# A change to a kernel

A Trainium2 kernel in raw Bass. Each change is traced through the code before it is run; then its result is given, and at the end why.

## The inputs

From the reference program:

~~~python
kernel_name = 'mk_gnn_preln_d4_gnn_r8_d1b5dc'
~~~

The reference program's inputs, by name, type and shape:

~~~text
x: float32 [384, 1024]
src: int32 [6144]
dst: int32 [6144]
edge_type_5: int32 [6144]
edge_type_8: int32 [6144]
edge_weight: float32 [6144]
L0_gnn_edge_type_weights: float32 [4]
L0_gnn_wq: float32 [1024, 1024]
L0_gnn_bq: float32 [1024]
L0_gnn_wk: float32 [1024, 1024]
L0_gnn_bk: float32 [1024]
L0_gnn_wv: float32 [1024, 1024]
L0_gnn_bv: float32 [1024]
L0_gnn_wiq: float32 [1024, 1024]
L0_gnn_biq: float32 [1024]
L0_gnn_wik: float32 [1024, 1024]
L0_gnn_bik: float32 [1024]
L0_gnn_wiv: float32 [1024, 1024]
L0_gnn_biv: float32 [1024]
L0_gnn_wo: float32 [1024, 1024]
L0_gnn_bo: float32 [1024]
L1_gnn_weight: float32 [8, 1024, 1024]
L1_gnn_root: float32 [1024, 1024]
L1_gnn_bias: float32 [1024]
L1_gnn_w_gate: float32 [2048, 1024]
L1_gnn_b_gate: float32 [1024]
L2_gnn_W_self0: float32 [1024, 1024]
L2_gnn_W_neigh0: float32 [1024, 1024]
L2_gnn_b0: float32 [1024]
L2_gnn_W_self1: float32 [1024, 1024]
L2_gnn_W_neigh1: float32 [1024, 1024]
L2_gnn_b1: float32 [1024]
L3_gnn_bias: float32 [1024]
~~~

## The kernel

This version passes the check below. Parts that the changes do not touch are left out, as marked.

~~~python
from contextlib import ExitStack
import concourse.bass as bass
from concourse import mybir
ALU = mybir.AluOpType
ACT = mybir.ActivationFunctionType
AX = mybir.AxisListType
F32 = mybir.dt.float32
F32R = mybir.dt.float32r
I32 = mybir.dt.int32
P = 128
RING = 4
EPS = 1e-5
MASKED = -1e30
def need(eng, sem, value):
    if not (isinstance(value, int) and value <= 0):
        eng.wait_ge(sem, value)
# ... lines 17 to 23 left out
def build(nc, x, src, dst, et5, et8, ew, etw, wq, bq, wk, bk, wv, bv, wiq, biq, wik, bik, wiv, biv,
          wo, bo, rel_w, root, bias1, w_gate, b_gate, w_self0, w_neigh0, b0, w_self1, w_neigh1, b1,
          bias3, out):
    N, D = x.shape
    E = src.shape[0]
    R = rel_w.shape[0]
    H = 16
    DH = D // H
    NT = N // P
    KT = D // P
    EC = E // P
    HALF = D // 2
# ... lines 36 to 42 left out
    with ctx:
        def sb(name, shape, dt, scope=ctx):
            return scope.enter_context(nc.sbuf_tensor(name, shape, dt))
        def sem(name):
            return ctx.enter_context(nc.semaphore(name))
        xres = sb("xres", [P, NT, D], F32)
        ident = sb("ident", [P, P], F32)
        ones_r = sb("ones_r", [P, P], F32R)
        total_r = sb("total_r", [P, NT, N], F32R)
        mask = sb("mask", [P, NT, N], F32)
        with ExitStack() as scope:
            sc_more = sb("sc_more", [P, 2, NT, N], F32, scope)
        rel_r = sb("rel_r", [P, 2, NT, N], F32R)
# ... lines 56 to 74 left out
        mv = sb("mv", [P, NT, 2], F32)
        std = sb("std", [P, NT, 1], F32)
        rstd = sb("rstd", [P, NT, 1], F32)
        shift = sb("shift", [P, NT, 1], F32)
# ... lines 79 to 85 left out
        whi_row = [w[:, :, :].rearrange("p k n -> p (k n)") for w in whi]
        wlo_row = [w[:, :, :].rearrange("p k n -> p (k n)") for w in wlo]
# ... lines 88 to 90 left out
            h0 = sb("h0", [P, NT, D], F32, scope)
# ... lines 92 to 113 left out
        with ExitStack() as scope:
            h = sb("h", [P, NT, D], F32, scope)
            h_row = [sb(f"h_row_{s}", [P, NT, D], F32R, scope) for s in ("hi", "lo")]
# ... lines 117 to 123 stand in the diff
        tanh_u = rows_b[:, :, :].rearrange("p r c -> p (r c)").rearrange("p (t d) -> p t d", t=NT)
        u_t = [a[:, :, :].rearrange("p t d -> p (t d)").rearrange("p (k n) -> p k n", k=KT)
# ... lines 126 to 132 left out
        ps = ctx.enter_context(nc.psum_tensor("ps", [P, 8, 512], F32))
        names = """x_in edges_in etw_in bcol_in brow_in out_stored
# ... lines 135 to 144 left out
            probs_turned pt_hi pt_lo pv_done spread_made spread_read pair_made pair_hi pair_lo last_lo
            y_evacuated y_turned y_added
# ... lines 147 to 153 stand in the diff
        mask_scattered = [sem(f"mask_scattered{q}") for q in range(GROUP)]
        counts_added = [sem(f"counts_added{q}") for q in range(GROUP)]
        weights_added = [sem(f"weights_added{q}") for q in range(GROUP)]
        rel_in = [sem(f"rel_in{i}") for i in range(2)]
# ... lines 158 to 160 left out
        T_ROOT = 7 * KT
        T_REL = T_ROOT + KT
        T_GX = T_REL + R * KT
        T_GU = T_GX + KT
        T_S0 = T_GU + KT
        T_N0 = T_S0 + KT
        T_S1 = T_N0 + KT
        T_N1 = T_S1 + KT
        T_END = T_N1 + KT
        W_CREDIT = RING
# ... lines 171 to 181 stand in the diff
            return (g * (KT // RING) + (j // RING + 1)) * 16 + (PIECES - 1) * 16 * (T_WO // RING)
# ... lines 183 to 187 left out
        def others(c):
            g = c // GROUP % (CHUNKS // GROUP)
            return slice(GROUP * P * g, GROUP * P * (g + 1)), slice(P * (GROUP - 1 - c % GROUP),
# ... lines 191 to 196 stand in the diff
        @block.sync
        def _(sp_):
            x_rows = x.rearrange("(t p) d -> p t d", p=P)
            for nt in range(NT):
                sp_.dma_start(xres[:, nt, :], x_rows[:, nt, :]).then_inc(x_part[nt], 16)
# ... lines 202 to 301 left out
            load(T_GX, lambda i: w_gate[bass.ds(i * P + D, P), :], KT // RING)
            load(T_GU, rows(w_gate), KT // RING)
            landed(sp_, weights_added, EC)
# ... lines 305 to 318 stand in the diff
            def turn_edges():
                pe.wait_ge(S["edge_rows"], 1)
                for f in range(4):
                    mm = pe.transpose(ps[:, 0, EC * f:EC * f + EC], e_row[:, f, :], ident[0:EC, 0:EC])
                mm.then_inc(S["edges_turned"], 1)
            def turn(y, source, f):
                need(pe, S["turn_lo"], y - 1)
# ... lines 326 to 331 stand in the diff
                if j >= 2:
                    pe.wait_ge(S["w_lo"], g * KT + (j - 1))
                for k in range(KT):
                    mm = pe.transpose(ps[:, 4 - 2 * (j % 2) + k // 4, P * (k % 4):P * (k % 4) + P],
                                      raw[j % RING][:, P * k:P * k + P], ident[:, :])
                mm.then_inc(S["weight_turned"], 1)
            def column_tile(g, j, a, ready=None):
                pe.wait_ge(S["w_lo"], g * KT + (j + 1))
                i = 0
                for k in range(KT):
                    if ready:
                        ready(k)
                    for stationary, moving in ((whi, 0), (whi, 1), (wlo, 0)):
                        mm = pe.matmul(ps[:, j % 2, 0:N], stationary[j % RING][:, k, :],
# ... lines 346 to 488 left out
            def row_tile(t, slot, stationary, k, nt, first=False, last=False):
                for a, weight in ((0, whi_row), (0, wlo_row), (1, whi_row)):
                    for f in range(2):
                        mm = pe.matmul(ps[:, 2 * nt + f, :], stationary[a][:, k, P * nt:P * nt + P],
                                       weight[slot][:, HALF * f:HALF * f + HALF],
                                       start=first and a == 0 and weight is whi_row,
                                       stop=last and a == 1, skip_group_check=True)
                return mm
            def row_block(t, slot, stationary, k, first=False, bank_free=None):
                pe.wait_ge(S["w_lo"], t + 1)
                for nt in range(NT):
                    if bank_free:
                        bank_free(nt)
                    mm = row_tile(t, slot, stationary, k, nt, first)
                mm.then_inc(S["w_used"], 1)
            def last_two_blocks(t, one, two, two_ready):
                pe.wait_ge(S["w_lo"], t + 2)
                row_tile(t, (KT - 2) % RING, *one, 0)
                row_tile(t, (KT - 2) % RING, *one, 1)
                two_ready()
                for nt in range(NT):
                    if nt == NT - 1:
                        mm = row_tile(t, (KT - 2) % RING, *one, nt)
# ... lines 512 to 522 stand in the diff
                if k:
                    pe.wait_ge(S["agg_read"], q * (KT + 1) + k)
                i = 0
                for s in range(NT):
                    for a in range(2):
                        mm = pe.matmul(ps[:, 7 - k % 2, 0:N], h_row[a][:, s, P * k:P * k + P],
                                       edges[:, s, :], start=i == 0, stop=i == 2 * NT - 1)
                        i += 1
                mm.then_inc(S["agg_ready"], 1)
            def aggregated(q, k):
                pe.wait_ge(S["mean_hi"], q * KT + (k + 1))
# ... lines 534 to 551 stand in the diff
                        sum_edges(q, edges, k + 1)
                    elif not last:
                        start_relation(q + 1, following, ready,
                                       lambda: pe.wait_ge(S["agg_read"], (q + 1) * (KT + 1)))
# ... lines 556 to 581 stand in the diff
                         counts_in(pair * 2 + 2, 0))
            relation(R - 2, T_REL + (R - 2) * KT, slots[0], False, slots[1], counts_in(R - 1, 1))
            relation(R - 1, T_REL + (R - 1) * KT, slots[1], True)
            pe.wait_ge(S["agg_read"], R * (KT + 1))
            for k in range(KT):
# ... lines 587 to 618 stand in the diff
                act.dma_start(e_in[:, f, :], field.rearrange("(c p) -> c p", p=P)).then_inc(S["edges_in"], 16)
# ... lines 620 to 622 left out
            def norm_std(n, nt):
                act.wait_ge(S["var_ready"], NT * n + nt + 1)
                act.activation(std[:, nt, :], mv[:, nt, 1:2], ACT.Sqrt, bias=epsc[:, 0:1]).then_inc(S["std_ready"], 1)
            def norm_relu(n, nt, target, parts):
                act.wait_ge(S["shift_ready"], NT * n + nt + 1)
                for part in parts:
                    act.activation(target[:, nt, part], xres[:, nt, part], ACT.Relu, bias=shift[:, nt, :],
                                   scale=rstd[:, nt, :]).then_inc(S["h_ready"], 1)
# ... lines 631 to 649 stand in the diff
                               xres[:, nt, :].rearrange("p (b f i) -> p b f i", f=KT, b=4)[:, :, k0:k1],
                               ACT.Relu, bias=shift[:, nt, :], scale=rstd[:, nt, :]).then_inc(S["h_ready"], 1)
# ... lines 652 to 656 left out
            HALVES = [slice(0, HALF), slice(HALF, D)]
# ... lines 658 to 673 left out
            def row_high_at(t):
                row_high(t, t % RING, use_of_slot(t // KT, t % KT))
# ... lines 676 to 785 left out
            def row_parts(n):
                for nt in range(NT):
                    act.wait_ge(S["h_ready"], H_ALL[n + 1])
                    if n == 1:
                        act.wait_ge(S["w_used"], T_S0 + W_CREDIT)
                    if n == 2:
                        act.wait_ge(S["agg_ready"], (KT + 1) * (R + 1))
# ... lines 793 to 806 stand in the diff
                    if isinstance(t0, int):
                        if t0 + k + 2 < T_END:
                            row_high_at(t0 + k + 2)
                    else:
                        row_high(t0 + (k + 2), (k + 2) % RING, use_of_slot(q + T_REL // KT, k + 2))
                    if k < KT - 1:
                        act.wait_ge(S["w_used"], t0 + (k + W_CREDIT))
                        mean_high(q, k + 1)
# ... lines 815 to 822 stand in the diff
            relation(R - 1, T_REL + (R - 1) * KT, True)
            for k in range(KT):
                row_high_at(T_GX + k + 2)
                turned_high(Y_U + k, u_t[0][:, k, :])
                if k == 0:
                    bias_row(b_gate, "u_ready", 2 * NT)
# ... lines 829 to 856 stand in the diff
            dve.sem_inc(S["w_used"], W_CREDIT)
# ... lines 858 to 862 left out
            def half_stats(nt, f):
                dve.bn_stats(stats[:, nt, f, :], xres[:, nt, HALF * f:HALF * f + HALF]).then_inc(S["half_stats_made"], 1)
            def var_of(n, nt):
                dve.wait_ge(S["half_stats_made"], 2 * NT * n + (NT + nt + 1 if n == 1 else 2 * nt + 2))
                dve.bn_aggr(mv[:, nt, :], stats[:, nt, :, :].rearrange("p a b -> p (a b)")).then_inc(S["var_ready"], 1)
            def norm_stats(n, nt):
                half_stats(nt, 0)
                half_stats(nt, 1)
                var_of(n, nt)
# ... lines 872 to 885 stand in the diff
            for nt in range(NT):
# ... lines 887 to 902 left out
            def meet(n):
# ... lines 904 to 908 left out
                cols, later = others(c)
# ... lines 910 to 914 left out
                    dve.sem_inc(S["rows_free"], 1)
# ... lines 916 to 921 stand in the diff
                dve.transpose(wt[j % 2], raw[j % RING][:, :]).then_inc(S["tile_turned"], 1)
            def tile_low(g, j):
                dve.wait_ge(S["w_hi"], g * KT + (j + 1))
                dve.tensor_tensor(wlo[j % RING][:, :, :].rearrange("p f (c o) -> p f c o", c=4), wt_tiles[j % 2],
                                  whi[j % RING][:, :, :].bitcast(F32).rearrange("p f (c o) -> p f c o", c=4),
                                  ALU.subtract).then_inc(S["w_lo"], 1)
# ... lines 928 to 965 left out
            def row_low(t, slot):
                dve.wait_ge(S["w_hi"], t + 1)
                dve.tensor_tensor(wlo_row[slot], raw[slot][:, :], whi_row[slot].bitcast(F32), ALU.subtract)\
                   .then_inc(S["w_lo"], 1)
# ... lines 970 to 1067 left out
            for j in range(KT):
# ... lines 1069 to 1074 left out
                if 4 < j:
                    dve.wait_ge(S["y_added"], KT // 2)
                    half_stats(j - 5, 0)
            add_y(KT - 1)
            dve.wait_ge(S["y_added"], KT)
# ... lines 1080 to 1098 stand in the diff
                c = r * CHUNKS + j
                if j == 0:
# ... lines 1101 to 1104 left out
                cols, _ = others(j)
# ... lines 1106 to 1111 left out
            def relation(q, t0, last, i=None):
                for k in range(KT):
                    if not isinstance(t0, int) or t0 + k + 2 < T_END:
                        row_low(t0 + (k + 2), (k + 2) % RING)
                    if k < KT - 1:
                        read_sums(q, k + 1)
                    if i is not None and k < CHUNKS:
                        sum_weights(q, i, k)
# ... lines 1120 to 1145 stand in the diff
                        dve.tensor_tensor(target[:, nt, half], ps[:, 2 * nt + f, :], brow[:, half], ALU.add)\
                           .then_inc(S[done], 1)
            dve.wait_ge(S["brow_in"], 16)
            add_bias(0, T_GX - 1, u, "u_ready")
# ... lines 1150 to 1206 stand in the diff
                dve.tensor_tensor(u[:, nt, 0:N], u[:, nt, 0:N], ps[:, nt, 0:N], ALU.add).then_inc(S["out_done"], 1)
        @block.gpsimd
        def _(pool):
            link = Chain(pool, S["pool_chain"])
            pool.memset(ident[:, :], 0.0).then_inc(S["ident_made"], 1)
# ... lines 1212 to 1284 left out
            def row_parts(n):
                for nt in range(NT):
                    pool.wait_ge(S["row_hi"], NT * n + nt + 1)
                    pool.tensor_tensor(h_row[1][:, nt, :], h[:, nt, :], h_row[0][:, nt, :].bitcast(F32), ALU.subtract)\
# ... lines 1289 to 1295 stand in the diff
                    pool.wait_ge(S["total_made"], r * NT + nt + 1)
                else:
                    pool.wait_ge(S["total_made"], NT)
                pool.wait_ge(rel_in[r % 2], 16 * (r // 2 + 1))
                pool.tensor_tensor(total_r[:, nt, :], total_r[:, nt, :].bitcast(F32),
                                   rel_r[:, r % 2, nt, :].bitcast(F32), ALU.add).then_inc(S["total_made"], 1)
            def add_weights(c):
# ... lines 1303 to 1306 left out
                    landed(pool, weights_added, c)
# ... lines 1308 to 1314 stand in the diff
            mean_low(0, 0)
            for r in range(R):
                for k in range(KT):
                    if r < R - 1 or k < KT - 1:
                        mean_low(r, k + 1)
                    if k < NT:
# ... lines 1321 to 1326 stand in the diff
            for nt in range(NT):
# ... lines 1328 to 1330 left out
                pool.tensor_tensor(xres[:, nt, :], xres[:, nt, :], h[:, nt, :], ALU.add).then_inc(S["gate_sum"], 1)
# ... lines 1332 to 1343 left out
                pool.tensor_tensor(u[:, nt, :], xres[:, nt, :], brow[:, :], ALU.add).then_inc(S["out_based"], 1)
# ... lines 1345 to 1366 left out
~~~

## The check

Each version is built for the chip and then run in the instruction-level simulator with its race detector on. The run must end, and the outputs must be finite and agree with the reference within bounds. A version can fail by a data race, a semaphore race, a deadlock, NaN or inf, wrong values, a read of memory that it has not written, or a refusal by the build. The simulator fills memory that was never written with NaN and refuses most reads of bytes that still belong to an earlier tile. The race detector takes semaphore waits and drains, with what follows from them, as order. Queue order serves between TensorE's matmuls and transposes, except in the row-tile case below; on another engine it does not order a compute instruction's write after an earlier compute instruction's read, whatever the distance. It also counts as data races, when nothing orders them, two engines on one PSUM bank and 32-partition quadrant, reads included; two matmuls from different row tiles of one tiling mode into one bank and quadrant; and two Pool instructions in which different Q7 cores both read or both write the same 16 partitions, the cores being counted from each operand's start partition. A wait on an engine's compute instruction covers its earlier compute instructions. Most reads of SBUF or PSUM bytes last written under another tensor's name are refused, padding included.

## Change 1, to the kernel above

~~~diff
--- before.py
+++ after.py
@@ -117,7 +117,7 @@
             h_t = [sb(f"h_t_{s}", [P, KT, N], F32R, scope) for s in ("hi", "lo")]
             mean_f = sb("mean_f", [P, 2, N], F32, scope)
             mean = [sb(f"mean_{s}", [P, 2, N], F32R, scope) for s in ("hi", "lo")]
-            cnt = sb("cnt", [P, N], F32, scope)
+            planes = sb("planes", [P, N], F32R, scope)
             inv = sb("inv", [P, N], F32, scope)
             u = sb("u", [P, NT, D], F32, scope)
             w3 = [sb(f"w3_{s}", [P, NT, N], F32R, scope) for s in ("hi", "lo")]
@@ -147,7 +147,7 @@
             row_hi row_lo agg_ready agg_read mean_hi mean_lo
             u_ready u_tanh gate_sum gate_product x_gated
             mid_ready x_based x_done w3_hi w3_lo out_based out_psum out_done
-            vec_chain pool_chain sum_ready inv_made held_vec held_pool""".split()
+            vec_chain pool_chain sum_ready half_ready planes_made inv_made held_vec held_pool""".split()
         S = {n: sem(n) for n in names}
         raw_in = [sem(f"raw_in{i}") for i in range(RING)]
         rows_in = [sem(f"rows_in{i}") for i in range(RING)]
@@ -171,11 +171,12 @@
         O_CREDIT = 2
         S_CREDIT = 2
         PAIR_AFTER = (17, 19, 21, 25, 27, 29)
-        Y_H1, Y_U, Y_H2, Y_MID, Y_H3 = (KT * n for n in range(5))
+        FIRST = KT // 2
+        TURNS = NT + KT - FIRST
+        Y_H1, Y_U, Y_H2, Y_MID, Y_H3 = 0, TURNS, TURNS + KT, 2 * TURNS + KT, 3 * TURNS + KT
         START = ((0, 0, KT), (1, 0, KT), (2, 0, KT // 2), (2, KT // 2, KT))
         def start_block(nt, k0, k1):
             return ps[:, 2 + 2 * nt + k0 // 4:2 + 2 * nt + k1 // 4, :].rearrange("p b (k n) -> p (b k) n", n=P)
-        H_FIRST = (3, 7, 13, 21, 25)
         H_ALL = (4, 10, 16, 22, 25)
         KEY, REL_KEY, KEY_T, TYPE = range(4)
         def use_of_slot(g, j):
@@ -191,6 +192,14 @@
                                                                     P * (2 * GROUP - 1 - c % GROUP))
         def score_bank(pair, nt):
             return 2 * (nt % 2) if pair else 4 - 2 * (nt % 2)
+        def place_of_mean(q, k):
+            return k % 3 if isinstance(q, int) and q >= R else k % 2
+        def sums_of(q, k):
+            i = place_of_mean(q, k)
+            return mean_f[:, i, :] if i < 2 else sc_more[:, 0, 0, :]
+        def mean_of(q, k, a):
+            i = place_of_mean(q, k)
+            return mean[a][:, i:i + 1, :] if i < 2 else rel_r[:, 0, 1 + a:2 + a, :]
         def hold(eng):
             eng.sem_inc(S["held_vec"] if eng is nc.vector else S["held_pool"], 1)
         block = ctx.enter_context(nc.Block())
@@ -305,14 +314,12 @@
             sp_.dma_start(mask[:, :, :], plane(weight_d, 0)).then_inc(S["weight_in"], 16)
             for t0, w in ((T_S0, w_self0), (T_N0, w_neigh0), (T_S1, w_self1), (T_N1, w_neigh1)):
                 load(t0, rows(w), KT // RING)
-            for nt in range(NT):
-                sp_.wait_ge(S["out_based"], nt + 1)
-                sp_.dma_start(out.rearrange("(t p) d -> p t d", p=P)[:, nt, N:D],
-                              u[:, nt, N:D]).then_inc(S["out_stored"], 16)
-            for nt in range(NT):
-                sp_.wait_ge(S["out_done"], nt + 1)
-                sp_.dma_start(out.rearrange("(t p) d -> p t d", p=P)[:, nt, 0:N],
-                              u[:, nt, 0:N]).then_inc(S["out_stored"], 16)
+            out_rows = out.rearrange("(t p) d -> p t d", p=P)
+            for signal, nt, cols in (("out_based", 0, slice(N, D)), ("out_based", 1, slice(N, D)),
+                                     ("out_done", 0, slice(0, N)), ("out_based", 2, slice(N, D)),
+                                     ("out_done", 1, slice(0, N)), ("out_done", 2, slice(0, N))):
+                sp_.wait_ge(S[signal], nt + 1)
+                sp_.dma_start(out_rows[:, nt, cols], u[:, nt, cols]).then_inc(S["out_stored"], 16)
             sp_.wait_ge(S["out_stored"], 16 * 2 * NT)
         @block.tensor
         def _(pe):
@@ -326,6 +333,12 @@
                 for nt in range(NT):
                     mm = pe.transpose(ps[:, 6 + y % 2, P * nt:P * nt + P],
                                       source[:, nt, P * f:P * f + P], ident[:, :])
+                mm.then_inc(S["turned"], 1)
+            def turn_tile(y, source, nt, blocks=FIRST):
+                need(pe, S["turn_lo"], y - 1)
+                for k in range(blocks):
+                    mm = pe.transpose(ps[:, 6 + y % 2, P * k:P * k + P],
+                                      source[:, nt, P * k:P * k + P], ident[:, :])
                 mm.then_inc(S["turned"], 1)
             def turn_weight(g, j):
                 pe.wait_ge(raw_in[j % RING], use_of_slot(g, j))
@@ -512,11 +525,36 @@
                         mm.then_inc(S["w_used"], 1)
                     mm = row_tile(t + 1, (KT - 1) % RING, *two, nt, last=True)
                     mm.then_inc(S["sum_ready" if nt < NT - 1 else "w_used"], 1)
+            def node_by_node(t, blocks, between, halves=False):
+                for nt in range(NT):
+                    if halves and nt == NT - 1:
+                        for f in range(2):
+                            for t_k, stationary, k, ready in blocks:
+                                for a, weight in ((0, whi_row), (0, wlo_row), (1, whi_row)):
+                                    mm = pe.matmul(ps[:, 2 * nt + f, :], stationary[a][:, k, P * nt:P * nt + P],
+                                                   weight[t_k % RING][:, HALF * f:HALF * f + HALF], start=False,
+                                                   stop=t_k == t + len(blocks) - 1 and a == 1, skip_group_check=True)
+                                if f:
+                                    mm.then_inc(S["w_used"], 1)
+                            if f == 0:
+                                mm.then_inc(S["half_ready"], 1)
+                                between(nt, 0)
+                        return
+                    for n, (t_k, stationary, k, ready) in enumerate(blocks):
+                        if nt == 0:
+                            pe.wait_ge(S["w_lo"], t_k + 1)
+                            ready()
+                        mm = row_tile(t_k, t_k % RING, stationary, k, nt, last=n == len(blocks) - 1)
+                        if nt == NT - 1:
+                            mm.then_inc(S["w_used"], 1)
+                            between(nt, n)
+                    if nt < NT - 1:
+                        mm.then_inc(S["sum_ready"], 1)
             def start_relation(q, edges, ready, a6):
                 a6()
                 ready()
-                for s in range(NT):
-                    mm = pe.matmul(ps[:, 6, 0:N], ones_r[:, :], edges[:, s, :], start=s == 0, stop=s == NT - 1)
+                pe.wait_ge(S["planes_made"], R + 1 if isinstance(q, int) and q > R else q + 1)
+                mm = pe.matmul(ps[:, 6, 0:N], ones_r[:, :], planes[:, :], start=True, stop=True)
                 mm.then_inc(S["agg_ready"], 1)
                 sum_edges(q, edges, 0)
             def sum_edges(q, edges, k):
@@ -534,18 +572,37 @@
                 pe.wait_ge(S["mean_lo"], q * KT + (k + 2))
             def counts_in(r, i):
                 return lambda: pe.wait_ge(rel_in[i], 16 * (r // 2 + 1) if isinstance(r, int) else r * 8 + 16 - 8 * i)
-            def own_product(t0, y0, source, q, edges, ready, first_free=None):
-                for k in range(KT):
-                    if k == 2:
-                        pe.wait_ge(S["h_ready"], H_ALL[max(q - R + 1, 0) + 1])
+            def own_product(t0, y0, source, q, edges, ready, ahead):
+                h0 = H_ALL[max(q - R + 1, 0)]
+                rest = y0 + NT - FIRST
+                units = {(0, -1): 0, (1, -1): 1, (2, -1): 2}
+                if ahead:
+                    units = {(0, 1): 1, (1, 2): 2} if ahead == 1 else {(0, 1): 2}
+                def unit(nt):
+                    pe.wait_ge(S["h_ready"], h0 + nt + 1)
+                    turn_tile(y0 + nt, source, nt)
+                for nt in range(NT):
+                    if (nt, -1) in units:
+                        unit(units[nt, -1])
+                    pe.wait_ge(S["turn_lo"], y0 + nt + 1)
+                    for k in range(FIRST):
+                        pe.wait_ge(S["w_lo"], t0 + k + 1)
+                        mm = row_tile(t0 + k, k % RING, h_t, k, nt, first=k == 0)
+                        if nt == NT - 1:
+                            mm.then_inc(S["w_used"], 1)
+                        if (nt, k) in units:
+                            unit(units[nt, k])
+                        if nt == NT - 1 and k % 2 == 0:
+                            pe.wait_ge(S["h_ready"], H_ALL[max(q - R + 1, 0) + 1])
+                            turn(rest + FIRST + k // 2, source, FIRST + k // 2)
+                for k in range(FIRST, KT):
                     if k == KT - 1:
                         pe.wait_ge(S["row_lo"], (q - R + 1) * NT + NT if q >= R else NT)
-                        start_relation(q, edges, ready, lambda: pe.wait_ge(S["turn_lo"], y0 + KT))
-                    pe.wait_ge(S["turn_lo"], y0 + k + 1)
-                    row_block(t0 + k, k % RING, h_t, k, first=k == 0,
-                              bank_free=first_free if k == 0 else None)
+                        start_relation(q, edges, ready, lambda: pe.wait_ge(S["turn_lo"], rest + KT))
+                    pe.wait_ge(S["turn_lo"], rest + k + 1)
+                    row_block(t0 + k, k % RING, h_t, k)
                     if k + 2 < KT:
-                        turn(y0 + k + 2, source, k + 2)
+                        turn(rest + k + 2, source, k + 2)
             def relation(q, t0, edges, last, following=None, ready=None):
                 for k in range(KT):
                     if k < KT - 1:
@@ -556,26 +613,25 @@
                     if not last or k < KT - 1:
                         aggregated(q, k)
                     if not last or k < KT - 2:
-                        row_block(t0 + k, k % RING, [m_pair(k, a) for a in range(2)], 0)
+                        row_block(t0 + k, k % RING, [mean_of(q, k, a) for a in range(2)], 0)
                 if last:
-                    last_two_blocks(t0 + KT - 2, *[([m_pair(k, a) for a in range(2)], 0)
+                    last_two_blocks(t0 + KT - 2, *[([mean_of(q, k, a) for a in range(2)], 0)
                                                    for k in (KT - 2, KT - 1)],
                                     lambda: aggregated(q, KT - 1))
-            def m_pair(k, a):
-                return mean[a][:, k % 2:k % 2 + 1, :]
-            def begin(q):
-                y0 = (Y_H1, Y_H2, Y_MID)[q]
-                pe.wait_ge(S["h_ready"], H_FIRST[q + 1])
-                if q == 0:
-                    pe.wait_ge(S["y_added"], KT)
-                else:
-                    pe.wait_ge(S["agg_read"], (KT + 1) * (R + q - 1))
-                turn(y0, h, 0)
-                turn(y0 + 1, h, 1)
-                return y0
-            y0 = begin(0)
+            def last_relation(q, t0, edges, between, halves=False):
+                def block(k):
+                    return t0 + k, [mean_of(q, k, a) for a in range(2)], 0, lambda: aggregated(q, k)
+                for k in range(KT - 3):
+                    sum_edges(q, edges, k + 1)
+                    if k == KT - 4:
+                        sum_edges(q, edges, k + 2)
+                    aggregated(q, k)
+                    row_block(t0 + k, k % RING, [mean_of(q, k, a) for a in range(2)], 0)
+                sum_edges(q, edges, KT - 1)
+                node_by_node(t0 + KT - 3, [block(k) for k in range(KT - 3, KT)], between, halves)
             slots = [rel_r[:, i, :, :] for i in range(2)]
-            own_product(T_ROOT, y0, h, 0, slots[0], counts_in(0, 0))
+            pe.wait_ge(S["y_added"], KT)
+            own_product(T_ROOT, Y_H1, h, 0, slots[0], counts_in(0, 0), 0)
             with pe.Fori(0, R // 2 - 1) as pair:
                 relation(pair * 2, T_REL + pair * 2 * KT, slots[0], False, slots[1], counts_in(pair * 2 + 1, 1))
                 relation(pair * 2 + 1, T_REL + pair * 2 * KT + KT, slots[1], False, slots[0],
@@ -587,32 +643,44 @@
                 row_block(T_GX + k, k % RING, h_t, k, first=k == 0,
                           bank_free=(lambda nt: pe.wait_ge(S["u_ready"], 2 * nt + 2)) if k == 0 else None)
                 turn(Y_U + k, u, k)
-            for k in range(KT):
+            for k in range(FIRST):
                 pe.wait_ge(S["turn_lo"], Y_U + k + 1)
-                if k < KT - 2:
-                    row_block(T_GU + k, k % RING, u_t, k)
-            last_two_blocks(T_GU + KT - 2, (u_t, KT - 2), (u_t, KT - 1), lambda: None)
-            y0 = begin(1)
+                row_block(T_GU + k, k % RING, u_t, k)
+            def first_of(q, y0, at):
+                def between(nt, n):
+                    if (nt, n) in at:
+                        if at[nt, n] == 0:
+                            pe.wait_ge(S["agg_read"], (KT + 1) * (R + q - 1))
+                        pe.wait_ge(S["h_ready"], H_ALL[q] + at[nt, n] + 1)
+                        turn_tile(y0 + at[nt, n], h, at[nt, n])
+                return between
+            def turned_u(k):
+                return lambda: pe.wait_ge(S["turn_lo"], Y_U + k + 1)
+            node_by_node(T_GU + FIRST, [(T_GU + k, u_t, k, turned_u(k)) for k in range(FIRST, KT)],
+                         first_of(1, Y_H2, {(NT - 1, 1): 0}))
             pe.wait_ge(S["total_made"], NT * (R + 1))
-            own_product(T_S0, y0, h, R, total_r, lambda: None)
-            relation(R, T_N0, total_r, True)
-            y0 = begin(2)
-            own_product(T_S1, y0, h, R + 1, total_r, lambda: None)
-            relation(R + 1, T_N1, total_r, True)
-            pe.wait_ge(S["h_ready"], H_ALL[4])
-            pe.wait_ge(S["agg_read"], (KT + 1) * (R + 2))
-            for f in range(NT):
-                turn(Y_H3 + f, h, f)
-            pe.wait_ge(S["turn_lo"], Y_H3 + NT)
+            own_product(T_S0, Y_H2, h, R, total_r, lambda: None, 1)
+            last_relation(R, T_N0, total_r, first_of(2, Y_MID, {(NT - 1, 0): 0, (NT - 1, 1): 1}))
+            own_product(T_S1, Y_MID, h, R + 1, total_r, lambda: None, 2)
+            def first_turned(nt, n):
+                pe.wait_ge(S["agg_read"], (KT + 1) * (R + 2))
+                pe.wait_ge(S["h_ready"], H_ALL[3] + 1)
+                turn_tile(Y_H3, h, 0, NT)
+            last_relation(R + 1, T_N1, total_r, first_turned, True)
+            pe.wait_ge(S["h_ready"], H_ALL[3] + 2)
+            turn_tile(Y_H3 + 1, h, 1, NT)
             pe.wait_ge(S["w3_lo"], 1)
             for nt in range(NT):
-                i = 0
-                for k in range(NT):
-                    for a, w in ((0, 0), (0, 1), (1, 0)):
+                for a, w in ((0, 0), (0, 1), (1, 0)):
+                    if w == 0:
+                        pe.wait_ge(S["turn_lo" if a else "turn_hi"], Y_H3 + nt + 1)
+                    for k in range(NT):
                         mm = pe.matmul(ps[:, nt, 0:N], h_t[a][:, k, P * nt:P * nt + P], w3[w][:, k, :],
-                                       start=i == 0, stop=i == 3 * NT - 1)
-                        i += 1
+                                       start=k == 0 and a == w, stop=k == NT - 1 and a == 1)
                 mm.then_inc(S["out_psum"], 1)
+                if nt == 0:
+                    pe.wait_ge(S["h_ready"], H_ALL[3] + 3)
+                    turn_tile(Y_H3 + 2, h, 2, NT)
         @block.scalar
         def _(act):
             for f, field in enumerate((src, dst, et8, et5)):
@@ -631,19 +699,11 @@
             def turned_high(y, target):
                 act.wait_ge(S["turned"], y + 1)
                 act.activation(target, ps[:, 6 + y % 2, 0:N], ACT.Copy).then_inc(S["turn_hi"], 1)
-            def layer_norm(n, target, parts, y0=None):
-                norm_std(n, 0)
-                norm_relu(n, 0, target, parts[:1])
-                norm_std(n, 1)
-                norm_std(n, 2)
-                for nt in range(1, NT):
-                    norm_relu(n, nt, target, parts[:1])
-                if len(parts) > 1:
-                    norm_relu(n, 0, target, parts[1:])
-                    turned_high(y0, h_t[0][:, 0, :])
-                    norm_relu(n, 1, target, parts[1:])
-                    turned_high(y0 + 1, h_t[0][:, 1, :])
-                    norm_relu(n, 2, target, parts[1:])
+            def tile_turned_high(y, nt, blocks=FIRST):
+                act.wait_ge(S["turned"], y + 1)
+                act.activation(h_t[0][:, 0:blocks, P * nt:P * nt + P],
+                               ps[:, 6 + y % 2, 0:P * blocks].rearrange("p (k n) -> p k n", n=P), ACT.Copy)\
+                   .then_inc(S["turn_hi"], 1)
             def norm_relu_0(nt, k0, k1):
                 act.wait_ge(S["shift_ready"], nt + 1)
                 act.activation(h0[:, nt, :].rearrange("p (f b i) -> p b f i", f=KT, b=4)[:, :, k0:k1],
@@ -793,14 +853,16 @@
                     act.activation(h_row[0][:, nt, :], h[:, nt, :], ACT.Copy).then_inc(S["row_hi"], 1)
             def mean_high(q, k):
                 act.wait_ge(S["agg_read"], q * (KT + 1) + (k + 2))
-                act.activation(mean[0][:, k % 2, :], mean_f[:, k % 2, :], ACT.Copy).then_inc(S["mean_hi"], 1)
+                act.activation(mean_of(q, k, 0)[:, 0, :], sums_of(q, k), ACT.Copy).then_inc(S["mean_hi"], 1)
             def own_product(n, t0, q):
-                for k in range(KT):
-                    row_high_at(t0 + k + 2)
-                    if k + 2 < KT:
-                        turned_high((Y_H1, Y_H2, Y_MID)[n] + k + 2, h_t[0][:, k + 2, :])
-                    if k == 1:
+                rest = (Y_H1, Y_H2, Y_MID)[n] + NT - FIRST
+                for k in range(FIRST, KT):
+                    turned_high(rest + k, h_t[0][:, k, :])
+                    row_high_at(t0 + k)
+                    if k == FIRST + 1:
                         row_parts(n)
+                row_high_at(t0 + KT)
+                row_high_at(t0 + KT + 1)
                 mean_high(q, 0)
             def relation(q, t0, last, more=True):
                 for k in range(KT):
@@ -815,8 +877,29 @@
                 if not last:
                     act.wait_ge(S["w_used"], t0 + (KT - 1 + W_CREDIT))
                     mean_high(q + 1, 0)
+            def last_relation(q, t0, more):
+                for k in range(KT - 1):
+                    if k < KT - 2:
+                        row_high_at(t0 + k + 2)
+                    act.wait_ge(S["w_used"], t0 + (k - 1 + W_CREDIT))
+                    mean_high(q, k + 1)
+                if more:
+                    row_high_at(t0 + KT)
             bias_row(bias1, "y_turned", KT)
-            layer_norm(1, h, HALVES, Y_H1)
+            FIRST_HALF, SECOND_HALF = HALVES[:1], HALVES[1:]
+            norm_std(1, 0)
+            norm_relu(1, 0, h, FIRST_HALF)
+            norm_std(1, 1)
+            norm_std(1, 2)
+            tile_turned_high(Y_H1, 0)
+            norm_relu(1, 1, h, FIRST_HALF)
+            tile_turned_high(Y_H1 + 1, 1)
+            norm_relu(1, 2, h, FIRST_HALF)
+            row_high_at(T_ROOT + 2)
+            tile_turned_high(Y_H1 + 2, 2)
+            row_high_at(T_ROOT + 3)
+            for nt in range(NT):
+                norm_relu(1, nt, h, SECOND_HALF)
             own_product(0, T_ROOT, 0)
             with act.Fori(0, R - 1) as r:
                 relation(r, T_REL + r * KT, False)
@@ -829,28 +912,57 @@
                     act.wait_ge(S["weight_sums"], EC + S_CREDIT)
                 elif k <= NT:
                     act.activation(tanh_u[:, k - 1, :], u[:, k - 1, :], ACT.Tanh).then_inc(S["u_tanh"], 1)
-            for k in range(KT):
+            for k in range(KT - 2):
                 row_high_at(T_GU + k + 2)
             bias_row(b0, "gate_sum", NT)
-            layer_norm(2, h, HALVES, Y_H2)
+            norm_std(2, 0)
+            norm_relu(2, 0, h, FIRST_HALF)
+            row_high_at(T_S0)
+            row_high_at(T_S0 + 1)
+            tile_turned_high(Y_H2, 0)
+            row_high_at(T_S0 + 2)
+            norm_std(2, 1)
+            row_high_at(T_S0 + 3)
+            norm_relu(2, 1, h, FIRST_HALF)
+            tile_turned_high(Y_H2 + 1, 1)
+            norm_std(2, 2)
+            norm_relu(2, 2, h, FIRST_HALF)
+            tile_turned_high(Y_H2 + 2, 2)
+            for nt in range(NT):
+                norm_relu(2, nt, h, SECOND_HALF)
             own_product(1, T_S0, R)
-            relation(R, T_N0, True)
+            last_relation(R, T_N0, True)
+            def mid_relu(nt, f):
+                half = HALVES[f]
+                act.wait_ge(S["mid_ready"], 2 * nt + f + 1)
+                act.activation(h[:, nt, half], h[:, nt, half], ACT.Relu).then_inc(S["h_ready"], 1)
+            mid_relu(0, 0)
+            mid_relu(1, 0)
+            tile_turned_high(Y_MID, 0)
+            row_high_at(T_S1 + 1)
+            row_high_at(T_S1 + 2)
+            tile_turned_high(Y_MID + 1, 1)
+            mid_relu(2, 0)
+            row_high_at(T_S1 + 3)
+            tile_turned_high(Y_MID + 2, 2)
             for nt in range(NT):
-                for f in range(2):
-                    half = slice(HALF * f, HALF * f + HALF)
-                    act.wait_ge(S["mid_ready"], 2 * nt + f + 1)
-                    act.activation(h[:, nt, half], h[:, nt, half], ACT.Relu).then_inc(S["h_ready"], 1)
+                mid_relu(nt, 1)
             bias_row(b1, "mid_ready", 2 * NT)
-            turned_high(Y_MID, h_t[0][:, 0, :])
-            turned_high(Y_MID + 1, h_t[0][:, 1, :])
             own_product(2, T_S1, R + 1)
             act.wait_ge(S["weight_in"], 16)
             act.activation(w3[0][:, :, :], mask[:, :, :], ACT.Copy).then_inc(S["w3_hi"], 1)
-            relation(R + 1, T_N1, True)
+            last_relation(R + 1, T_N1, False)
             bias_row(bias3, "x_based", NT)
-            layer_norm(3, h, [slice(0, N)])
-            for f in range(NT):
-                turned_high(Y_H3 + f, h_t[0][:, f, :])
+            FIRST_THIRD = [slice(0, N)]
+            norm_std(3, 0)
+            norm_relu(3, 0, h, FIRST_THIRD)
+            norm_std(3, 1)
+            norm_relu(3, 1, h, FIRST_THIRD)
+            tile_turned_high(Y_H3, 0, NT)
+            tile_turned_high(Y_H3 + 1, 1, NT)
+            norm_std(3, 2)
+            norm_relu(3, 2, h, FIRST_THIRD)
+            tile_turned_high(Y_H3 + 2, 2, NT)
         @block.vector
         def _(dve):
             link = Chain(dve, S["vec_chain"])
@@ -872,14 +984,8 @@
             def norm_shift(n, nt):
                 dve.wait_ge(S["std_ready"], NT * n + nt + 1)
                 link(dve.reciprocal(rstd[:, nt, :], std[:, nt, :]))
-                dve.scalar_tensor_tensor(shift[:, nt, :], mv[:, nt, 0:1], -1.0, rstd[:, nt, :], ALU.mult, ALU.mult)\
+                dve.tensor_scalar(shift[:, nt, :], mv[:, nt, 0:1], rstd[:, nt, :], -1.0, ALU.mult, ALU.mult)\
                    .then_inc(S["shift_ready"], 1)
-            def layer_norm(n, complete):
-                complete(0, lambda: None)
-                complete(1, lambda: norm_shift(n, 0))
-                complete(2, lambda: None)
-                norm_shift(n, 1)
-                norm_shift(n, 2)
             def start_stats(nt):
                 dve.wait_ge(x_part[nt], 16)
                 norm_stats(0, nt)
@@ -916,6 +1022,12 @@
             def turned_low(y, target, hi):
                 dve.wait_ge(S["turn_hi"], y + 1)
                 dve.tensor_tensor(target, ps[:, 6 + y % 2, 0:N], hi.bitcast(F32), ALU.subtract).then_inc(S["turn_lo"], 1)
+            def tile_turned_low(y, nt, blocks=FIRST):
+                dve.wait_ge(S["turn_hi"], y + 1)
+                cols = slice(P * nt, P * nt + P)
+                dve.tensor_tensor(h_t[1][:, 0:blocks, cols],
+                                  ps[:, 6 + y % 2, 0:P * blocks].rearrange("p (k n) -> p k n", n=P),
+                                  h_t[0][:, 0:blocks, cols].bitcast(F32), ALU.subtract).then_inc(S["turn_lo"], 1)
             def turn_tile(g, j):
                 need(dve, S["w_lo"], g * KT + (j - 1))
                 dve.wait_ge(raw_in[j % RING], use_in_pieces(g, j))
@@ -1080,19 +1192,24 @@
             def read_sums(q, k):
                 dve.wait_ge(S["agg_ready"], q * (KT + 1) + (k + 2))
                 need(dve, S["mean_lo"], q * KT + k)
-                dve.tensor_tensor(mean_f[:, k % 2, :], ps[:, 7 - k % 2, 0:N], inv[:, :], ALU.mult)\
+                dve.tensor_tensor(sums_of(q, k), ps[:, 7 - k % 2, 0:N], inv[:, :], ALU.mult)\
                    .then_inc(S["agg_read"], 1)
             def read_counts(q):
                 dve.wait_ge(S["agg_ready"], q * (KT + 1) + 1)
-                dve.tensor_scalar(cnt[:, :], ps[:, 6, 0:N], 1.0, None, ALU.max).then_inc(S["agg_read"], 1)
+                need(dve, S["agg_read"], q * (KT + 1))
+                dve.tensor_scalar(inv[:, :], ps[:, 6, 0:N], 1.0, None, ALU.max).then_inc(S["agg_read"], 1)
                 dve.wait_ge(S["agg_read"], q * (KT + 1) + 1)
-                dve.reciprocal(inv[:, :], cnt[:, :]).then_inc(S["inv_made"], 1)
+                dve.reciprocal(inv[:, :], inv[:, :]).then_inc(S["inv_made"], 1)
                 dve.wait_ge(S["inv_made"], q + 1)
+            def low_at(t):
+                row_low(t, t % RING)
             def own_product(n, t0, q):
-                for k in range(KT):
-                    row_low(t0 + k + 2, (k + 2) % RING)
-                    if k + 2 < KT:
-                        turned_low((Y_H1, Y_H2, Y_MID)[n] + k + 2, h_t[1][:, k + 2, :], h_t[0][:, k + 2, :])
+                rest = (Y_H1, Y_H2, Y_MID)[n] + NT - FIRST
+                for k in range(FIRST, KT):
+                    turned_low(rest + k, h_t[1][:, k, :], h_t[0][:, k, :])
+                    low_at(t0 + k)
+                low_at(t0 + KT)
+                low_at(t0 + KT + 1)
                 read_counts(q)
                 read_sums(q, 0)
             def sum_weights(r, i, j):
@@ -1120,26 +1237,40 @@
                 if not last:
                     read_counts(q + 1)
                     read_sums(q + 1, 0)
+            def last_relation(q, t0, more):
+                for k in range(KT - 1):
+                    if k < KT - 2:
+                        low_at(t0 + k + 2)
+                    read_sums(q, k + 1)
+                if more:
+                    low_at(t0 + KT)
             def sum_of(n, t_last, nt):
                 if nt < NT - 1:
                     dve.wait_ge(S["sum_ready"], (NT - 1) * n + nt + 1)
                 else:
                     dve.wait_ge(S["w_used"], t_last + 1 + W_CREDIT)
-            def second_half(nt, meanwhile):
-                half_stats(nt, 1)
-                meanwhile()
-                var_of(1, nt)
-            layer_norm(1, second_half)
-            turned_low(Y_H1, h_t[1][:, 0, :], h_t[0][:, 0, :])
-            turned_low(Y_H1 + 1, h_t[1][:, 1, :], h_t[0][:, 1, :])
+            half_stats(0, 1)
+            var_of(1, 0)
+            half_stats(1, 1)
+            norm_shift(1, 0)
+            var_of(1, 1)
+            half_stats(2, 1)
+            var_of(1, 2)
+            norm_shift(1, 1)
+            norm_shift(1, 2)
+            tile_turned_low(Y_H1, 0)
+            tile_turned_low(Y_H1 + 1, 1)
+            low_at(T_ROOT + 2)
+            tile_turned_low(Y_H1 + 2, 2)
+            low_at(T_ROOT + 3)
             own_product(0, T_ROOT, 0)
             with dve.Fori(0, R // 2 - 1) as pair:
                 relation(pair * 2, T_REL + pair * 2 * KT, False, 0)
                 relation(pair * 2 + 1, T_REL + pair * 2 * KT + KT, False, 1)
             relation(R - 2, T_REL + (R - 2) * KT, False, 0)
             relation(R - 1, T_REL + (R - 1) * KT, True, 1)
-            def add_bias(n, t_last, target, done):
-                for nt in range(NT):
+            def add_bias(n, t_last, target, done, tiles=range(NT)):
+                for nt in tiles:
                     sum_of(n, t_last, nt)
                     for f in range(2):
                         half = slice(HALF * f, HALF * f + HALF)
@@ -1150,57 +1281,88 @@
             for k in range(KT):
                 row_low(T_GX + k + 2, (k + 2) % RING)
                 turned_low(Y_U + k, u_t[1][:, k, :], u_t[0][:, k, :])
-            for k in range(KT):
-                row_low(T_GU + k + 2, (k + 2) % RING)
-            def gated(nt):
+            for k in range(KT - 2):
+                low_at(T_GU + k + 2)
+            def gate_of(nt):
                 sum_of(1, T_S0 - 1, nt)
                 dve.wait_ge(S["gate_sum"], nt + 1)
                 for f in range(2):
                     half = slice(HALF * f, HALF * f + HALF)
                     dve.tensor_tensor(h[:, nt, half], ps[:, 2 * nt + f, :], tanh_u[:, nt, half], ALU.mult)\
                        .then_inc(S["gate_product"], 1)
+            def add_gated(nt):
                 for f in range(2):
                     half = slice(HALF * f, HALF * f + HALF)
                     dve.wait_ge(S["gate_product"], 2 * nt + f + 1)
                     dve.tensor_tensor(xres[:, nt, half], xres[:, nt, half], h[:, nt, half], ALU.add)\
                        .then_inc(S["x_gated"], 1)
-            def gated_stats(nt, meanwhile):
+            def gated_stats(nt):
                 for f in range(2):
                     dve.wait_ge(S["x_gated"], 2 * nt + f + 1)
                     half_stats(nt, f)
-                meanwhile()
                 var_of(2, nt)
-            for nt in range(NT):
-                gated(nt)
-            layer_norm(2, gated_stats)
-            turned_low(Y_H2, h_t[1][:, 0, :], h_t[0][:, 0, :])
-            turned_low(Y_H2 + 1, h_t[1][:, 1, :], h_t[0][:, 1, :])
+            gate_of(0)
+            add_gated(0)
+            gated_stats(0)
+            norm_shift(2, 0)
+            gate_of(1)
+            add_gated(1)
+            low_at(T_S0)
+            tile_turned_low(Y_H2, 0)
+            gated_stats(1)
+            low_at(T_S0 + 1)
+            norm_shift(2, 1)
+            low_at(T_S0 + 2)
+            low_at(T_S0 + 3)
+            gate_of(2)
+            tile_turned_low(Y_H2 + 1, 1)
+            add_gated(2)
+            gated_stats(2)
+            norm_shift(2, 2)
+            tile_turned_low(Y_H2 + 2, 2)
             own_product(1, T_S0, R)
-            relation(R, T_N0, True)
+            last_relation(R, T_N0, True)
             dve.wait_ge(S["brow_in"], 16 * 3)
-            add_bias(2, T_S1 - 1, h, "mid_ready")
-            turned_low(Y_MID, h_t[1][:, 0, :], h_t[0][:, 0, :])
-            turned_low(Y_MID + 1, h_t[1][:, 1, :], h_t[0][:, 1, :])
+            add_bias(2, T_S1 - 1, h, "mid_ready", (0, 1))
+            tile_turned_low(Y_MID, 0)
+            low_at(T_S1 + 1)
+            low_at(T_S1 + 2)
+            tile_turned_low(Y_MID + 1, 1)
+            add_bias(2, T_S1 - 1, h, "mid_ready", (2,))
+            low_at(T_S1 + 3)
+            tile_turned_low(Y_MID + 2, 2)
             own_product(2, T_S1, R + 1)
             dve.wait_ge(S["w3_hi"], 1)
             dve.tensor_tensor(w3[1][:, :, :], mask[:, :, :], w3[0][:, :, :].bitcast(F32), ALU.subtract)\
                .then_inc(S["w3_lo"], 1)
-            relation(R + 1, T_N1, True)
+            last_relation(R + 1, T_N1, False)
             dve.wait_ge(S["x_based"], NT)
-            def summed(nt, meanwhile):
+            def add_half(nt, f):
+                half = slice(HALF * f, HALF * f + HALF)
+                dve.tensor_tensor(xres[:, nt, half], xres[:, nt, half], ps[:, 2 * nt + f, :], ALU.add)\
+                   .then_inc(S["x_done"], 1)
+            def summed(nt):
                 sum_of(3, T_END - 1, nt)
                 for f in range(2):
-                    half = slice(HALF * f, HALF * f + HALF)
-                    dve.tensor_tensor(xres[:, nt, half], xres[:, nt, half], ps[:, 2 * nt + f, :], ALU.add)\
-                       .then_inc(S["x_done"], 1)
-                meanwhile()
+                    add_half(nt, f)
                 for f in range(2):
                     dve.wait_ge(S["x_done"], 2 * nt + f + 1)
                     half_stats(nt, f)
                 var_of(3, nt)
-            layer_norm(3, summed)
-            for f in range(NT):
-                turned_low(Y_H3 + f, h_t[1][:, f, :], h_t[0][:, f, :])
+            summed(0)
+            norm_shift(3, 0)
+            summed(1)
+            tile_turned_low(Y_H3, 0, NT)
+            norm_shift(3, 1)
+            for f, (signal, value) in enumerate((("half_ready", 1), ("w_used", T_END + W_CREDIT))):
+                dve.wait_ge(S[signal], value)
+                add_half(NT - 1, f)
+                dve.wait_ge(S["x_done"], 2 * NT - 1 + f)
+                half_stats(NT - 1, f)
+            var_of(3, NT - 1)
+            tile_turned_low(Y_H3 + 1, 1, NT)
+            norm_shift(3, NT - 1)
+            tile_turned_low(Y_H3 + 2, 2, NT)
             for nt in range(NT):
                 dve.wait_ge(S["out_psum"], nt + 1)
                 dve.wait_ge(S["out_based"], nt + 1)
@@ -1289,7 +1451,7 @@
                         .then_inc(S["row_lo"], 1)
             def mean_low(q, k):
                 pool.wait_ge(S["mean_hi"], q * KT + (k + 1))
-                pool.tensor_tensor(mean[1][:, k % 2, :], mean_f[:, k % 2, :], mean[0][:, k % 2, :].bitcast(F32),
+                pool.tensor_tensor(mean_of(q, k, 1)[:, 0, :], sums_of(q, k), mean_of(q, k, 0)[:, 0, :].bitcast(F32),
                                    ALU.subtract).then_inc(S["mean_lo"], 1)
             def count_in(r, nt):
                 if r:
@@ -1308,7 +1470,15 @@
                 pool.indirect_dma_start(weight_d, bass.IndirectOffsetOnAxis(ap=cell[:, 2, c:c + 1], axis=0),
                                         weight_sum[:, c:c + 1], None, compute_op=ALU.add)\
                     .then_inc(weights_added[c % GROUP], 16)
+            def sum_planes(q, counts):
+                if q:
+                    pool.wait_ge(S["agg_ready"], (q - 1) * (KT + 1) + 1)
+                link(pool.tensor_tensor(planes[:, :], counts[:, 0, :].bitcast(F32), counts[:, 1, :].bitcast(F32), ALU.add))
+                pool.tensor_tensor(planes[:, :], planes[:, :].bitcast(F32), counts[:, 2, :].bitcast(F32), ALU.add)\
+                    .then_inc(S["planes_made"], 1)
             row_parts(0)
+            pool.wait_ge(rel_in[0], 16)
+            sum_planes(0, rel_r[:, 0, :, :])
             for nt in range(NT):
                 pool.sem_inc(S["total_made"], 1)
             pool.wait_ge(S["weights_zeroed"], 16)
@@ -1321,6 +1491,12 @@
                         count_in(r, k)
                     if k < CHUNKS:
                         add_weights(r * CHUNKS + k)
+                    if k == KT - 3 and r + 1 < R:
+                        pool.wait_ge(rel_in[(r + 1) % 2], 16 * ((r + 1) // 2 + 1))
+                        sum_planes(r + 1, rel_r[:, (r + 1) % 2, :, :])
+                    if k == KT - 3 and r + 1 == R:
+                        pool.wait_ge(S["total_made"], NT * (R + 1))
+                        sum_planes(R, total_r)
             for nt in range(NT):
                 link(pool.tensor_tensor(xres[:, nt, :], xres[:, nt, :], h[:, nt, :], ALU.add))
             pool.wait_ge(S["brow_in"], 16 * 2)
~~~

### Trace

**1. The hunks, in order.**
- `cnt` becomes `planes` (F32R, same bytes). Semaphores `half_ready` and `planes_made` are new.
- `FIRST` and `TURNS` are new, the `Y_*` bases are renumbered and `H_FIRST` goes. `sums_of`/`mean_of` add a third mean slot in `sc_more`/`rel_r`.
- The output DMAs are reordered.
- PE gains `turn_tile` and `node_by_node`. `start_relation` uses one matmul on `planes`. `own_product` is rebuilt tile by tile, and `last_relation` is added.
- ACT and DVE replace `layer_norm` with explicit sequences, and weight splits (`row_high_at`, `low_at`) move.
- DVE computes `inv` in place and rewrites `shift` as `tensor_scalar`.
- Pool gains `sum_planes`; `mean_low` uses the new slots.

**2. Sizes.** START ends at KT, four blocks go to a bank, and output banks are `2 * nt + f` below 6, so NT = 3. `HALF` fills a 512-column bank, so D = 1024, KT = 8, FIRST = 4, TURNS = 7. The bases are Y_H1 = 0, Y_U = 7, Y_H2 = 15, Y_MID = 22, Y_H3 = 29. One stage makes 3 tile turns plus turns for k = 4..7, which is 7. With `rest = y0 - 1`, k = 4 is y0+3 and k = 7 is y0+6. The count agrees.

**3. `planes`.** Does Pool overwrite it while PE reads? `sum_planes(q)` waits `agg_ready` at (q-1)·9+1, the count matmul that read the previous value. The two Pool adds are separated by `link`. For q = R, `total_made` reaches NT·(R+1) = 27 from 3 initial increments plus 8·3. For q = R+1 PE waits R+1 again and nothing rewrites the sum. Could waiting for `rel_in` at k = KT-3 block Pool too early? `mean_low(r, 6)` has been issued by then, so PE can still finish block 6, the point at which it formerly waited for the same load. This part is ordered.

**4. Third mean slot.** `sc_more[:, 0, 0, :]` is written and read under its own name, while `rel_r[:, 0, 1]` and `rel_r[:, 0, 2]` are separate thirds. Even if `rel_r` sits on the bytes of `sc_more`, they do not overlap. Blocks 5, 6, 7 use slots 2, 0, 1. `mean_high(q, 5)` waits `w_used` at t0+3+4, so block 2, the previous user of slot 2, has been consumed. The Pool calls of `mean_low` for q = R and R+1 are left out.

**5. `inv` in place.** The max writes `inv`, and `agg_read` at q·9+1 is awaited before the reciprocal. The `need` at q·9 covers the earlier reads. `tensor_scalar` with a pointer scalar and an immediate is a one-tensor form, and `link` precedes it. Nothing is wrong there.

**6. `own_product` at T_ROOT, PE side.** The call is `own_product(T_ROOT, Y_H1, h, 0, slots[0], counts_in(0, 0), 0)`. With `ahead` = 0 the table stays `{(0, -1): 0, (1, -1): 1, (2, -1): 2}`. Run by hand:
- nt = 0: `unit(0)` waits `h_ready` 5 and raises `turned` to 1; then PE waits `turn_lo` 1.
- k = 0: waits `w_lo` T_ROOT+1, three products into each of banks 0 and 1.
- k = 1: waits `w_lo` T_ROOT+2. The pair (0, 1) is not in the table, so no turn is issued.
- k = 2: waits `w_lo` T_ROOT+3.
- k = 3: waits `w_lo` T_ROOT+4.
- Only then does nt = 1 issue `unit(1)`, which raises `turned` to 2.

Question: can `w_lo` reach T_ROOT+3 before `unit(1)`?

**7. Who makes `w_lo` T_ROOT+3.** It is the `row_low` of weight block T_ROOT+2, whose `dve.wait_ge(S["w_hi"], t + 1)` needs ACT's `row_high_at(T_ROOT + 2)`. Could left-out attention code have split that block already? The removed `own_product` bodies began at k = 0 with `row_high_at(t0 + k + 2)` and `row_low(t0 + k + 2, ...)`, so the unchanged code before them ends with T_ROOT+1. The counts carry no credit: block t is awaited as t+1 in both `w_hi` and `w_lo`. So T_ROOT+2 is produced only by the new sequences:
- ACT: `tile_turned_high(Y_H1, 0)`, `norm_relu(1, 1, ...)`, `tile_turned_high(Y_H1 + 1, 1)`, `norm_relu(1, 2, ...)`, then `row_high_at(T_ROOT + 2)`.
- DVE: `tile_turned_low(Y_H1, 0)`, `tile_turned_low(Y_H1 + 1, 1)`, then `low_at(T_ROOT + 2)`.

**8. The cycle.** ACT's `tile_turned_high(Y_H1 + 1, 1)` executes `act.wait_ge(S["turned"], y + 1)` with y = 1, so it needs `turned` = 2. Turns are counted only by PE, and Y_H1 = 0 makes `unit(0)` the first, so 2 means `unit(1)`. PE stands at nt = 0, k = 2 on `w_lo` T_ROOT+3. DVE stands at `turn_hi` 2, which ACT has not raised. Each queue is in order: the Trainium skill's page "PSUM — Partial Sum Buffer" calls the ScalarE and VectorE queues strict FIFO, so the later splits cannot pass the blocked waits. PE waits for DVE's `low_at(T_ROOT + 2)`; DVE and ACT wait for PE's second tile turn. No Pool or sync instruction printed raises `turned` or `w_lo`. The cycle is closed and does not depend on timing.

**9. The other two calls.** With `ahead` = 1 the table is `{(0, 1): 1, (1, 2): 2}`. Unit 1 is issued after k = 1, and ACT splits T_S0..T_S0+3 before `tile_turned_high(Y_H2 + 1, 1)`. With `ahead` = 2, units 0 and 1 are turned during the preceding `node_by_node`; unit 2 comes after (0, 1), and T_S1+3 is split before tile 2 and needs only `mid_relu(2, 0)`. These two agree; only the first call lacks an early unit 1.

**10. Remaining places.** In `node_by_node` with `halves`, `w_used` rises three times in f = 1 and `half_ready` once, as DVE awaits. The reordered output DMAs still total 6·16, matching the last wait. The h_ready bases 4, 10, 16, 22 match the first-half-then-second-half order.

**11. Weighing.** The one fault found is the wait cycle at T_ROOT, reached on every schedule before any later change is exercised. The forecast is that the run stops with PE, ACT and DVE waiting on one another.

Verdict before the run: it deadlocks (chance of passing: 4 in 100).

### Result

The version deadlocked.

~~~text
DeadlockException: Deadlock detected!
simulate(): machine quiescent with 56 timeline(s) still parked — deadlock:
  core 0 I-3011: parked on SemWait { wait: SyncWait { sync_type: semaphore, id: 147, ant_name: Some("w_lo"), wait_mode: sem_ge_imm, wait_value: Some(59), wait_reg: None }, receive_overhead_ns: 29 }
  core 0 I-443: parked on SemWait { w
~~~

## Trying a fix

Step 8's cycle: the message's `w_lo` 59 is PE at T_ROOT+3; the rest is cut. Unit 1 must precede k = 2, unit 2 precede k = 3. Likewise `tile_turned_low(Y_H3, 0, NT)` waits for ACT, whose earlier `norm_relu(3, 1, ...)` needs `norm_shift(3, 1)` behind it; these swap.

~~~diff
--- before.py
+++ after.py
@@ -576,5 +576,5 @@
                 h0 = H_ALL[max(q - R + 1, 0)]
                 rest = y0 + NT - FIRST
-                units = {(0, -1): 0, (1, -1): 1, (2, -1): 2}
+                units = {(0, -1): 0, (0, 1): 1, (0, 2): 2}
                 if ahead:
                     units = {(0, 1): 1, (1, 2): 2} if ahead == 1 else {(0, 1): 2}
@@ -1353,6 +1353,6 @@
             norm_shift(3, 0)
             summed(1)
+            norm_shift(3, 1)
             tile_turned_low(Y_H3, 0, NT)
-            norm_shift(3, 1)
             for f, (signal, value) in enumerate((("half_ready", 1), ("w_used", T_END + W_CREDIT))):
                 dve.wait_ge(S[signal], value)
~~~

Unit 1 now follows k = 1, whose weight was split earlier, and releases the split of T_ROOT+2. Unit 2 follows k = 2 and releases T_ROOT+3. In the last norm, `norm_shift(3, 1)` needs only `norm_std(3, 1)`, which ACT reaches first. Turn numbers and banks keep their order. The left-out Pool calls and the many later stages that the deadlock hid remain the risk; the printed counts agree, so a pass is likely. Chance of passing: 82 in 100.

The patched version passed the check.

The run confirms that the patched version ends with right values; it was not run on a chip, and neither edit was tested alone. The patch cures both cycles and keeps the change's node-by-node order. On PE, tile 2's turn now precedes tile 0's k = 3 product. That product had to follow tile 2's first-half norm in any case, because ACT's `norm_relu(1, 2, ...)` already stood before `row_high_at(T_ROOT + 2)` and `row_high_at(T_ROOT + 3)`. "Unit 1 must precede k = 2" holds only while ACT and DVE keep their orders; splitting T_ROOT+2 and T_ROOT+3 before tile 1 would also serve. "Split earlier" guesses at left-out lines.

## Why change 1 failed

Rule, from the code: a wait may not depend on work queued behind an instruction that needs what the waiter issues only after that wait. Before the change, `begin(0)` issued the first two turns ahead of every product of `own_product`, so ACT's and DVE's waits for them held up no weight that PE needed first. The same rule covers the final norm, where the old `layer_norm` on DVE finished all `norm_shift` calls before the first `turned_low`.

A chip would hang too: the Trainium skill's PSUM page makes the ScalarE and VectorE queues strict FIFO, and its hang guide lists unsatisfiable semaphore waits among the causes.

The trace in hindsight. Steps 6 to 8 decided it. Step 7 inferred from removed loop bodies that left-out code stops at T_ROOT+1; the place of the parked wait fits that. Step 3's "8·3" takes R = 8, as in the printed shape of `L1_gnn_weight`; the total NT·(R+1) holds for any R. Step 4 left Pool's unseen `mean_low` calls open; the patched version passed with them as they stand. The trace overlooked one thing: step 10 did not follow the Y_H3 sequence, where ACT's `norm_relu(3, 1, ...)` before `tile_turned_high(Y_H3, 0, NT)` closes a second cycle with DVE's order. No run showed that cycle by itself.

To carry over. When semaphore-linked work is reordered by hand on several in-order queues, list each queue's waits for every call, the first and the final stage included, and check that no wait needs work queued behind an instruction that needs what the waiter issues only after that wait.
